# A change to a kernel

A Trainium2 kernel in raw Bass. Each change is traced through the code before it is run; then its result is given, and at the end why.

## The kernel

This version passes the check below. Parts that the changes do not touch are left out, as marked.

~~~python
import numpy as np
import concourse.bass as bass
from concourse import mybir
from contextlib import ExitStack
F32, F32R, F16 = mybir.dt.float32, mybir.dt.float32r, mybir.dt.float16
BF16, I32 = mybir.dt.bfloat16, mybir.dt.int32
ALU, ACT = mybir.AluOpType, mybir.ActivationFunctionType
AX = mybir.AxisListType
P, D = 128, 256
HEADS, HID, FEAT = 4, 256, 64
ATT = 2 * FEAT + 1
EPS = 1e-5
HALF = 5
CHUNK = 4
class Steps:
    def __init__(self, eng, sem):
        self.eng, self.sem, self.base, self.n = eng, sem, 0, 0
    def done(self, ins):
        ins.then_inc(self.sem, 1)
        self.n += 1
    def wait(self, back=0):
        self.eng.wait_ge(self.sem, self.base + (self.n - back))
    def loop(self, n, body):
# ... lines 24 to 26 left out
        if n > 1:
            with self.eng.Fori(1, n) as j:
# ... lines 29 to 34 left out
def skewed(eng, n, unroll, stages):
    def step(j, q):
        for fn, lag in stages:
            t = j * unroll + (q - lag)
            if not isinstance(t, int) or 0 <= t < n:
                fn(t, (q - lag) % unroll)
    rounds, left = n // unroll, n % unroll
    for j in range(min(2, rounds)):
        for q in range(unroll):
            step(j, q)
    if rounds > 2:
        with eng.Fori(2, rounds) as j:
            for q in range(unroll):
                step(j, q)
    for q in range(left + max(lag for _, lag in stages)):
        step(rounds, q)
def ringed(eng, n, unroll, stages):
    def step(j, q):
        for fn, lag in stages:
            t = j * unroll + (q - lag)
            if not isinstance(t, int) or 0 <= t < n:
                fn(t, (q - lag) % unroll, j + (q - lag) // unroll)
    for q in range(unroll):
        step(0, q)
    with eng.Fori(1, n // unroll) as j:
        for q in range(unroll):
            step(j, q)
    for q in range(n % unroll + max(lag for _, lag in stages)):
        step(n // unroll, q)
def after(t, k):
    return not isinstance(t, int) or t >= k
def row1(ap):
    return ap.unsqueeze(0)
def build(nc, x, src, dst, edge_weight, node_vec, W_mean, b_mean, W_ego, b_ego, W_nb, b_nb, gate_weight,
          gate_bias, W1, b1, W2, b2, A1, ab1, A2, ab2, out):
    N, E = x.shape[0], src.shape[0]
    NT = N // P
    ITER = NT // (2 * HALF)
    assert ITER * 2 * HALF == NT
    EC, ER = E // P, E % P
    ET = EC + 1
    assert ER and ET % CHUNK == 0 and ET % 2 == 0
    assert N < 1 << 16
    NCH = ET // CHUNK
    with ExitStack() as ctx:
        def sb(n, s, d=F32):
            return ctx.enter_context(nc.sbuf_tensor(n, s, d))
        def sem(n):
            return ctx.enter_context(nc.semaphore(n))
        part = [ExitStack()]
        def tmp(n, s, d=F32):
            return part[0].enter_context(nc.sbuf_tensor(n, s, d))
        def give_back():
            part[0].close()
            part[0] = ExitStack()
# ... lines 90 to 95 stand in the diff
        rec_tab = nc.dram_tensor("rec_tab", [P * ET, 4], F32).ap()
        rec_mid = nc.dram_tensor("rec_mid", [P * ET, 4], F32).ap()
        edge_tab = nc.dram_tensor("edge_tab", [ET, P, 2 * D], F32).ap()
        DIG = 256
        ident = sb("ident", [P, P])
        iota_d = sb("iota_d", [P, DIG], F16)
        iota_p = sb("iota_p", [P, 1])
        below = sb("below", [P, P])
        zero_row = sb("zero_row", [P, U])
# ... lines 105 to 134 left out
        nv = sb("nv", [P, NT + 1])
        gates = sb("gates", [P, NT + 1, 3])
# ... lines 137 to 146 left out
        earlier_back = sb("earlier_back", [P, P], F16)
        rest_back = sb("rest_back", [P, P], F16)
        ones_back = sb("ones_back", [P, P], F16)
        ident_back = sb("ident_back", [P, P], F16)
        up_back = sb("up_back", [P, P], F16)
        down_back = sb("down_back", [P, P], F16)
        in_sem = sem("inputs_loaded")
# ... lines 154 to 160 stand in the diff
        act_hop = sem("act_hop")
        pool_hop, dve_hop = sem("pool_hop"), sem("dve_hop")
        pc = [0]
        with nc.Block() as block:
            @block.sync
            def _(sp):
                n = [0]
                def load(dst_, src_):
                    sp.dma_start(dst_, src_).then_inc(in_sem, 16)
                    n[0] += 1
                sp.wait_ge(const_ready, 1)
# ... lines 172 to 177 left out
                load(nv[:, 0:NT], node_vec[0:P * NT].rearrange("(p t) -> p t", p=P))
                load(nv[:, NT:NT + 1], node_vec[N - P:N].unsqueeze(1))
# ... lines 180 to 207 left out
            def _(pool):
                g = nc.gpsimd
                hop = Steps(pool, pool_hop)
                hop.done(g.memset(ew[:, :], 0.0))
                hop.done(g.memset(zero_row[:, :], 0.0))
                hop.done(g.iota(tmp_i[:, 0, :], pattern=[[0, ET]], base=N, channel_multiplier=0))
                hop.done(g.iota(tmp_i[:, 1, :], pattern=[[0, ET]], base=0, channel_multiplier=0))
                hop.wait()
                pool.sem_inc(const_ready, 1)
# ... lines 217 to 225 left out
                hop.done(g.affine_select(out=ident[:, :], in_=ident[:, :], compare_op=ALU.not_equal, fill=1.0,
                                         base=0, pattern=[[-1, P]], channel_multiplier=1))
                hop.done(g.affine_select(out=below[:, :], in_=below[:, :], compare_op=ALU.is_gt, fill=0.0,
                                         base=0, pattern=[[1, P]], channel_multiplier=-1))
                hop.wait()
                pool.sem_inc(const_ready, 1)
            @block.scalar
            def _(act):
# ... lines 234 to 240 left out
                rest = N - P * NT
                act.dma_start(hc_tab[P * NT:N, 0, :], zero_row[0:rest, :]).then_inc(c_zeroed, 16)
                act.dma_start(hc_tab[N:N + P, :, :], zero_row[:, :].unsqueeze(1).to_broadcast([P, 2, U]))\
# ... lines 244 to 279 left out
                    st.done(v.tensor_scalar(back[:, :], forth[:, :], -1.0, None, ALU.mult))
                st.done(v.tensor_scalar(w_node[:, :, 0:256], w_node[:, :, 0:256], 0.5, None, ALU.mult))
                st.wait()
                st.done(v.tensor_copy(w_nb[:, :, 0:256], w_node[:, :, 0:256]))
                dve.wait_ge(act1, 4)
                st.done(v.tensor_tensor(w1l[:, :, :], w1f[:, :, :], w1h[:, :, :].bitcast(F32), ALU.subtract))
                st.wait()
# ... lines 287 to 293 stand in the diff
        stats = tmp("stats", [P, TEN, 6])
        mv = tmp("mv", [P, TEN, 2])
        var_s = tmp("var_s", [P, TEN])
        sd_s = tmp("sd_s", [P, TEN])
        r_s = tmp("r_s", [P, TEN])
        nb_s = tmp("nb_s", [P, TEN])
        x_in = [sem(f"x_in{s}") for s in range(2)]
        h_out = [sem(f"h_out{s}") for s in range(2)]
        o_out = [sem(f"o_out{s}") for s in range(2)]
        xt_ready, xt_copied, p_ready = sem("xt_ready"), sem("xt_copied"), sem("p_ready")
        opened = sem("opened")
        seeded, a_done, h_done, s_done = sem("seeded"), sem("a_done"), sem("h_done"), sem("s_done")
        mv_done, var_ready, sd_ready, r_done, nb_ready, o_done = (sem(n) for n in (
            "mv_done", "var_ready", "sd_ready", "r_done", "nb_ready", "o_done"))
        x_main = x[0:P * NT].rearrange("(p t) d -> p t d", p=P)
        c_main = hc_tab[0:P * NT].rearrange("(p t) two d -> p t two d", p=P)
        h_main = hc_tab[0:P * NT].rearrange("(p t) two d -> p t two d", p=P)
        o_main = out[0:P * NT].rearrange("(p t) d -> p t d", p=P)
        PAIRS = ET // 2
        rec2 = tmp("rec2", [P, ET, 4])
        CR = 12
        oh = tmp("oh", [P, CR, 2 * DIG], F16)
        hist = tmp("hist", [P, 2 * DIG])
        scan = tmp("scan", [P, 2 * DIG])
        first_at = tmp("first_at", [P, 2 * DIG])
        SR = 5
        sel = tmp("sel", [P, SR, CHUNK])
# ... lines 321 to 327 stand in the diff
        FORTH = (earlier16, rest16, ones16, ident16, earlier_up, rest_down)
        BACK = (earlier_back, rest_back, ones_back, ident_back, up_back, down_back)
        STREAMS = (FORTH, BACK)
        FOLD = P * PAIRS
# ... lines 332 to 338 stand in the diff
        RS = 16
        SLOTS = [len(range(q, ET, RS)) for q in range(RS)]
        BIG = float(1 << 20)
        ends = tmp("ends", [P, ET])
        in_head = tmp("in_head", [P, ET])
        count = tmp("count", [P, ET])
        all_one = tmp("all_one", [P, ET])
# ... lines 346 to 351 left out
        cn = [tmp(f"cn{q}", [P, U]) for q in range(RS)]
        accT = [tmp(f"accT{b}", [P, D]) for b in range(4)]
        carry = tmp("carry", [P, D])
        head_c = tmp("head_c", [P, U])
        carry_c = tmp("carry_c", [P, U])
        deg_all = tmp("deg_all", [P, 2])
        tab_ready, dve3 = sem("tab_ready"), sem("dve3")
        i_full = sem("i_full")
        xg_in = [sem(f"xg_in{q}") for q in range(RS // 2)]
        cn_out = [sem(f"cn_out{q}") for q in range(RS // 2)]
        acc_ready, turned, turned_out, prod_ready, cn_ready = (sem(n) for n in (
            "acc_ready", "turned", "turned_out", "prod_ready", "cn_ready"))
        first_turned, mask_ready, carry_ready, carry_out, head_in, fix_ready, fix_out = (sem(n) for n in (
# ... lines 365 to 386 left out
        def rounds(eng, round_):
            at = 0
            for k, (a, b) in enumerate(LOOPS):
                for j in range(at, a):
                    round_(j, None)
                with eng.Fori(a, b) as j:
                    round_(j, k)
                at = b
            for j in range(at, ITER):
                round_(j, None)
        with nc.Block() as block:
            @block.sync
            def _(sp):
                def load(j, s):
                    if later(j):
                        sp.wait_ge(a_done, j * TEN + (s + 1) * HALF - TEN)
                    sp.dma_start(X[s][:, :, :], x_main[:, bass.ds(j * TEN + s * HALF, HALF), :])\
# ... lines 404 to 410 stand in the diff
                    sp.dma_start(o_main[:, bass.ds(j * TEN + s * HALF, HALF), :], O[s][:, :, :])\
                        .then_inc(o_out[s], 16)
                def clear(j):
                    sp.dma_start(c_main[:, bass.ds(j * ZT, ZT), 0, :],
                                 zero_row[:, :].unsqueeze(1).to_broadcast([P, ZT, U])).then_inc(c_zeroed, 16)
                def half(j, s, clears):
                    if not isinstance(j, int) or j < ITER - 1:
                        load(j + 1, s)
                    elif s == 0:
                        sp.wait_ge(a_done, NT - HALF)
# ... lines 421 to 436 stand in the diff
                for s in range(2):
                    store_o(ITER - 2, s)
                    half(ITER - 1, s, False)
                for s in range(2):
                    store_o(ITER - 1, s)
                for s in range(2):
# ... lines 443 to 449 stand in the diff
                sp.wait_ge(o_out[0], 16 * ITER + 16)
            @block.gpsimd
            def _(pool):
                g = nc.gpsimd
# ... lines 454 to 475 stand in the diff
                g.dma_start(rec2[:, :, :], rec_mid.rearrange("(p t) f -> p t f", p=P)).then_inc(rec_in, 16)
                pool.wait_ge(rec_in, 16)
                sort_pass(1, rec2, rec_tab)
                flat = rec_tab.rearrange("(p t) f -> p t f", p=P)
                g.dma_start(rec[:, :, :], flat).then_inc(rec_in, 16)
                with nc.allow_non_contiguous_dma(reason="one key for each partition"):
                    g.dma_start(edge_key[0:P - 1, 0:1], flat[1:P, 0, 0:1]).then_inc(rec_in, 16)
                    g.dma_start(edge_key[1:P, 1:2], flat[0:P - 1, ET - 1, 0:1]).then_inc(rec_in, 16)
                pool.wait_ge(c_zeroed, 16 * (NT // ZT + 2))
                pool.wait_ge(tab_ready, 1)
                def index(t, q, n):
# ... lines 487 to 492 left out
                    pool.sem_inc(pool_hop, 1)
                    g.tensor_copy(e_idx[:, q:q + many, :], idx_s[:, bass.ds(t, many), :]).then_inc(i_full, many)
                def fetch(t, q, n):
                    if q % 2 == 0:
# ... lines 497 to 500 left out
                        pool.sem_inc(pool_hop, 1)
                    g.indirect_dma_start(out=xg[q % RS][:, :], out_offset=None, in_=x,
                                         in_offset=bass.IndirectOffsetOnAxis(e_idx[:, q, 0:1], 0))\
                        .then_inc(xg_in[q % RS // 2], 16)
                def put(t, q, n):
                    if q % 2 == 0:
                        pool.wait_ge(cn_ready, t + 2)
                        pool.sem_inc(pool_hop, 1)
                    g.indirect_dma_start(out=hc_halves, out_offset=bass.IndirectOffsetOnAxis(e_idx[:, q, 2:3], 0),
                                         in_=cn[q % RS][:, :], in_offset=None, bounds_check=last_half, oob_is_err=False)\
                        .then_inc(cn_out[q % RS // 2], 16)
                ringed(pool, ET, 2 * RS, [(put, 10), (index, 0), (fetch, 0)])
                for r in range(RS // 2):
                    pool.wait_ge(cn_out[r], (SLOTS[2 * r] + SLOTS[2 * r + 1]) * 16)
                g.dma_start(head_c[:, :], hc_tab[N:N + P, 0, :]).then_inc(head_in, 16)
                pool.wait_ge(fix_ready, 1)
                g.indirect_dma_start(out=hc_halves, out_offset=bass.IndirectOffsetOnAxis(fix_i[:, 0:1], 0),
                                     in_=carry_c[:, :], in_offset=None, bounds_check=last_half, oob_is_err=False)\
# ... lines 519 to 521 left out
            def _(act):
# ... lines 523 to 534 left out
                def select(k, s, w, r):
                    act.wait_ge(look_b, s + (1 + k * PAIRS))
                    if w % 2 == 0 and (k or after(s, TEN)):
                        act.wait_ge(conv_done, (r * SR + w // 2 - SR + 1 + k * NCH) * 2)
                    act.sem_inc(act_hop, 1)
# ... lines 540 to 542 left out
                def root(t0, s, n):
                    act.wait_ge(var_ready, t0 + 1)
                    a.activation(sd_s[:, s * HALF:s * HALF + n], var_s[:, s * HALF:s * HALF + n], ACT.Sqrt)\
                        .then_inc(sd_ready, 1)
                def norm(t, half, i):
                    s, k = i // HALF, i % HALF
# ... lines 549 to 551 left out
                    a.activation(O[s][:, k, :], H[s][:, k, 0:D], ACT.Identity, bias=nb_s[:, i:i + 1],
# ... lines 553 to 558 left out
                def main_part(t, q, n):
# ... lines 560 to 562 left out
                    a.activation(cn[q][:, :], bank[PRODS[q % 4]][:, 0:U], ACT.Copy, scale=row_b[:, bass.ds(t, 1)])\
# ... lines 564 to 569 left out
                def side(j, i, part):
                    now = j * TEN + i if isinstance(j, int) else None
                    for k, begin in enumerate((SORT1, SORT2)):
                        if part == 1 + k or now is not None and begin <= now < begin + PAIRS:
# ... lines 574 to 584 left out
                def round_(j, part):
                    for i in range(TEN):
                        t = j * TEN + i
                        seed(t + 1, (i + 1) % TEN)
                        if not isinstance(t, int) or t + 2 <= NT:
                            copy_x(t + 2, (i + 2) % TEN, part)
                        if later(j):
                            if i == 2:
                                root(j * 2 - 1, 1, HALF)
                            if i < HALF - 1:
                                norm(t - (TEN - 1), j * 2 - 2, i + 1)
                            elif i < TEN - 1:
                                norm(t - (TEN - 1), j * 2 - 1, i + 1)
                        if i == 7:
                            root(j * 2, 0, HALF)
                        if i == TEN - 1:
                            norm(j * TEN, j * 2, 0)
# ... lines 602 to 606 left out
                root(ITER * 2 - 1, 1, HALF)
                for k in range(1, TEN):
                    norm(NT - TEN + k, ITER * 2 - 2 + k // HALF, k)
                root(ITER * 2, 0, 1)
                norm(NT, ITER * 2, 0)
            @block.vector
            def _(dve):
                v = nc.vector
                st = Steps(dve, dve3)
                def first(t, i):
                    s, k = i // HALF, i % HALF
                    dve.wait_ge(p_ready, t + 1)
                    if after(t, TEN):
                        dve.wait_ge(o_done, t - (TEN - 1))
                        if k == 0:
                            dve.wait_ge(h_out[s], (t - i) // TEN * 16 if isinstance(t, int) else hround[0] * 16)
                    if k == 0:
                        many = HALF if not isinstance(t, int) or t < NT else 1
                        v.tensor_copy(H[s][:, 0:many, D:D + 3], gates[:, bass.ds(t, many), :])
                    v.scalar_tensor_tensor(out=H[s][:, k, 0:D], in0=bank[1 + i % 2][:, 0:D],
                                           scalar=gates[:, bass.ds(t, 1), 1], in1=X[s][:, k, :], op0=ALU.mult,
                                           op1=ALU.add).then_inc(a_done, 1)
                def add(t, i):
                    s, k = i // HALF, i % HALF
                    dve.wait_ge(a_done, t + 1)
                    v.scalar_tensor_tensor(out=H[s][:, k, 0:D], in0=bank[1 + i % 2][:, D:2 * D],
                                           scalar=gates[:, bass.ds(t, 1), 2], in1=H[s][:, k, 0:D], op0=ALU.mult,
                                           op1=ALU.add).then_inc(h_done, 1)
                def stat(t, i):
                    s, k = i // HALF, i % HALF
                    dve.wait_ge(h_done, t + 1)
                    v.bn_stats(stats[:, i, :], H[s][:, k, 0:D]).then_inc(s_done, 1)
                def variances(t_end, half, s, n):
                    dve.wait_ge(s_done, t_end)
                    dve.sem_inc(dve_hop, 1)
                    for k in range(n):
                        ins = v.bn_aggr(mv[:, s * HALF + k, :], stats[:, s * HALF + k, :])
                    ins.then_inc(mv_done, 1)
                    dve.wait_ge(mv_done, half + 1)
                    v.tensor_scalar(var_s[:, s * HALF:s * HALF + n], mv[:, s * HALF:s * HALF + n, 1], 1.0 + EPS,
                                    EPS * EPS, ALU.mult, ALU.add).then_inc(var_ready, 1)
                def scales(half, s, n):
                    sl = slice(s * HALF, s * HALF + n)
# ... lines 650 to 654 left out
                def count_tile(t, q):
                    if after(t, CR):
                        dve.wait_ge(oh_used, t - (CR - 1))
                    for d in range(2):
                        ins = v.tensor_scalar(oh[:, q, d * DIG:(d + 1) * DIG], iota_d[:, :],
                                              dig[:, d, bass.ds(t, 1)], None, ALU.is_equal)
                    ins.then_inc(oh_ready, 1)
                def first_places():
# ... lines 663 to 676 left out
                    dve.sem_inc(first_ready, 1)
# ... lines 678 to 685 left out
                def pair_digits(k, s, w):
                    if k or after(s, TEN):
                        dve.wait_ge(look_b, s - 5 + k * PAIRS)
                    for h in range(2):
                        ins = v.tensor_scalar(oh[:, w, h * DIG:(h + 1) * DIG], iota_d[:, :],
                                              dig[:, k, bass.ds(s + (w % 2 * (PAIRS - 1) + h), 1)], None, ALU.is_equal)
                    ins.then_inc(pair_ready, 1)
                def select(k, s, w):
                    dve.wait_ge(look_a, s + (1 + k * PAIRS))
                    dve.sem_inc(dve_hop, 1)
                    q = w % 2 * 2
                    v.scalar_tensor_tensor(out=junk[:, 0, w % 2, :], in0=iota_d[:, :],
                                           scalar=dig[:, k, bass.ds(s + w % 2 * (PAIRS - 1), 1)],
# ... lines 699 to 701 left out
                def convert(k, c, b, n):
                    dve.wait_ge(sel_a, c * 2 + (2 + k * PAIRS))
                    dve.wait_ge(sel_b, c * 2 + (2 + k * PAIRS))
                    dve.sem_inc(dve_hop, 1)
# ... lines 706 to 720 left out
                    if k or after(c, SR):
                        dve.wait_ge(rec_out[b], (n + k * CHUNKS_IN[b]) * 64)
# ... lines 723 to 726 left out
                    else:
                        v.tensor_copy(idx1[:, b, :], sel[:, b, :]).then_inc(idx_ready, 1)
                        dve.sem_inc(conv_done, 2)
                LEAD, LAG = 2, 1
                def sort_step(k, begin, j, i, part):
# ... lines 732 to 735 left out
                    if part == 1 + k or now is not None and begin + LAG <= now < begin + LAG + PAIRS:
                        s, w, r = pairs(j, i, begin + LAG)
                        if w % 2:
                            convert(k, r * SR + w // 2, w // 2, r)
                    if part == 1 + k or now is not None and begin <= now < begin - LEAD + PAIRS:
                        s, w, r = pairs(j, i, begin - LEAD)
                        pair_digits(k, s, w)
                    if part == 1 + k or now is not None and begin <= now < begin + PAIRS:
# ... lines 744 to 746 left out
                def tables():
# ... lines 748 to 752 left out
                    st.done(v.tensor_scalar(own_row[:, :], iota_p[:, :], 2.0, float(2 * N), ALU.mult, ALU.add))
# ... lines 754 to 757 left out
                    st.done(v.tensor_scalar(pad_neg[:, :], key, float(N), None, ALU.is_ge))
                    st.done(v.tensor_copy(idx_s[:, :, 0], rec[:, :, 1]))
                    st.done(v.tensor_scalar(idx_s[:, :, 1], key, float(N - 1), None, ALU.min))
# ... lines 761 to 793 left out
                    dve.sem_inc(tab_ready, 1)
                def shares():
# ... lines 796 to 798 left out
                    dve.sem_inc(tab_ready, 1)
                def fix_rows():
# ... lines 801 to 810 left out
                    dve.sem_inc(mask_ready, 1)
# ... lines 812 to 820 left out
                def fix_sum():
                    dve.wait_ge(head_in, 16)
                    dve.wait_ge(prod_ready, ET + 1)
                    st.done(v.tensor_tensor(head_c[:, :], bank[6][:, 0:U], head_c[:, :], ALU.add))
                    st.wait()
                    v.tensor_scalar(carry_c[:, :], head_c[:, :], deg_all[:, 1:2], None, ALU.mult).then_inc(fix_ready, 1)
                def run_sum(t, q, n):
# ... lines 828 to 832 left out
                    v.scalar_tensor_tensor(out=acc[q][:, :], in0=acc[(q - 1) % RS][:, :],
                                           scalar=same[:, bass.ds(t, 1)], in1=xg[q][:, :], op0=ALU.mult,
                                           op1=ALU.add).then_inc(acc_ready, 1)
                def side(j, i, part):
# ... lines 837 to 849 left out
                    if now == TABLES + 1:
                        shares()
                    if part == 3 or now is not None and SUMS <= now:
                        for t, k, r in tiles_of(j, i, SUMS):
                            if not isinstance(t, int) or t < ET:
                                run_sum(t, k % RS, r + k // RS)
                    if now is not None and now - FIX in (0, 2, 5):
# ... lines 857 to 863 stand in the diff
                        first(j * TEN + i, i)
                        if i == 0 and later(j):
                            stat(j * TEN - 1, TEN - 1)
                            variances(j * TEN, j * 2 - 1, 1, HALF)
                        elif i:
                            stat(j * TEN + (i - 1), i - 1)
                        add(j * TEN + i, i)
                        if i == 2 and later(j):
                            scales(j * 2 - 1, 1, HALF)
                        if i == 5:
                            variances(j * TEN + HALF, j * 2, 0, HALF)
                        if i == 7:
                            scales(j * 2, 0, HALF)
                        side(j, i, part)
                rounds(dve, round_)
                stat(NT - 1, TEN - 1)
                variances(NT, ITER * 2 - 1, 1, HALF)
                scales(ITER * 2 - 1, 1, HALF)
                hround[0] = ITER
                first(NT, 0)
                add(NT, 0)
                stat(NT, 0)
                variances(NT + 1, ITER * 2, 0, 1)
                scales(ITER * 2, 0, 1)
            @block.tensor
            def _(pe):
                t_ = nc.tensor
                def turn(t, i, jx, part=None):
                    s, k = i // HALF, i % HALF
# ... lines 893 to 914 left out
                def start_places(k):
                    pe.wait_ge(first_ready, 1)
                    if k:
                        pe.wait_ge(sel_a, PAIRS)
                        pe.wait_ge(sel_b, PAIRS)
                    for pair, places in zip(BANKS, ((first_at, first_low), (scan, hist))):
                        for b, place in zip(pair, places):
                            t_.matmul(bank[b][:, 0:DIG], ident[:, :], place[:, k * DIG:(k + 1) * DIG], start=True,
# ... lines 923 to 927 left out
                def rest(k, s, w):
                    earlier, rest_, ones, ident_, up, down = STREAMS[w % 2]
                    pe.wait_ge(sel_a, s + (1 + k * PAIRS))
                    joined(0, w, rest_, 0)
                    joined(0, w, ones, 1)
                    pe.wait_ge(sel_b, s + (1 + k * PAIRS))
                    joined(1, w, down, 1)
                    joined(1, w, ident_, 1)
                def look(k, s, w):
                    earlier, rest_, ones, ident_, up, down = STREAMS[w % 2]
                    pe.wait_ge(pair_ready, s + (1 + k * PAIRS))
# ... lines 939 to 955 left out
                def product_sum(t, q):
# ... lines 957 to 959 left out
                    for c in range(2):
                        ins = t_.matmul(bank[PRODS[q % 4]][:, 0:U], accT[q % 4][:, c * P:(c + 1) * P], w_nb[:, c, :],
# ... lines 962 to 985 left out
                def side(j, i, part):
# ... lines 987 to 991 left out
                    for k, begin in enumerate((SORT1, SORT2)):
                        if part == 1 + k or now is not None and begin <= now < begin + PAIRS:
# ... lines 994 to 1004 left out
                def round_(j, part):
                    for i in range(TEN):
                        t = j * TEN + i
                        product(t, i)
                        if not isinstance(t, int) or t + 2 <= NT:
# ... lines 1010 to 1017 left out
                product(NT, 0)
        give_back()
        US = ET // 2
        u_idx = tmp("u_idx", [P, 2, 2, 4], I32)
        u_hc = [tmp(f"u_hc{s}", [P, 4, 2 * U]) for s in range(2)]
# ... lines 1023 to 1038 left out
        u_full = sem("u_full")
        u_in = [sem(f"u_in{s}") for s in range(2)]
        u_scaled, u_gated, u_sum = sem("u_scaled"), sem("u_gated"), sem("u_sum")
        opened_s, s_seeded = sem("scores_opened"), sem("scores_seeded")
        names = ("v_stat v_mv v_var v_sd v_r v_nb v_x t_ready t_high t_low w1_ready act_hid dve_hid w2_ready "
                 "cat_ready f_ready a_ready at_read dots_done sc_done").split()
        (v_stat, v_mv, v_var, v_sd, v_r, v_nb, v_x, t_ready, t_high, t_low, w1_ready, act_hid, dve_hid, w2_ready,
         cat_ready, f_ready, a_ready, at_read, dots_done, sc_done) = (sem(n) for n in names)
        x_out = [sem(f"x_out{s}") for s in range(2)]
        f_out = [sem(f"f_out{s}") for s in range(2)]
        with nc.Block() as block:
            @block.gpsimd
            def _(pool):
                g = nc.gpsimd
                def fetch(u, s):
# ... lines 1054 to 1056 left out
                    pool.sem_inc(pool_hop, 1)
                    g.tensor_copy(u_idx[:, s, :, :], idx_s[:, bass.ds(u * 2, 2), :]).then_inc(u_full, 1)
                    pool.wait_ge(u_full, u + 1)
                    pool.sem_inc(pool_hop, 1)
                    for b in range(2):
                        g.indirect_dma_start(out=u_hc[s][:, b, :], out_offset=None, in_=hc_rows,
                                             in_offset=bass.IndirectOffsetOnAxis(u_idx[:, s, b, 1:2], 0))\
                            .then_inc(u_in[s], 16)
                        g.indirect_dma_start(out=u_hc[s][:, 2 + b, :], out_offset=None, in_=hc_rows,
                                             in_offset=bass.IndirectOffsetOnAxis(u_idx[:, s, b, 0:1], 0))\
                            .then_inc(u_in[s], 16)
                def gate(u, s):
# ... lines 1069 to 1071 left out
                    pool.sem_inc(pool_hop, 1)
                    c = u_hc[s][:, :, 0:U].rearrange("p k (t d) -> p k t d", t=3)
# ... lines 1074 to 1076 left out
                    pool.sem_inc(pool_hop, 1)
                    g.tensor_tensor(u_hc[s][:, :, P:D], u_hc[s][:, :, P:D], u_hc[s][:, :, D:U], ALU.add)\
                        .then_inc(u_gated, 1)
                skewed(pool, US, 2, [(gate, 1), (fetch, 0)])
            @block.sync
            def _(sp):
                def keep_x(u, s):
                    sp.wait_ge(v_x, u * 4 + 4)
                    sp.dma_start(edge_tab[bass.ds(u * 2, 2), :, 0:D].rearrange("b p d -> p b d"),
                                 u_x[s][:, 0:2, :]).then_inc(x_out[s], 16)
                def keep_f(u, s):
                    sp.wait_ge(f_ready, u * 2 + 2)
                    sp.dma_start(edge_tab[bass.ds(u * 2, 2), :, D:2 * D].rearrange("b p d -> p b d"),
                                 feat[s][:, :, :]).then_inc(f_out[s], 16)
                skewed(sp, US, 2, [(keep_x, 0), (keep_f, 1)])
                for s in range(2):
                    sp.wait_ge(x_out[s], US // 2 * 16)
                    sp.wait_ge(f_out[s], US // 2 * 16)
            @block.scalar
            def _(act):
                a = nc.scalar
                def root(u, s):
                    act.wait_ge(v_var, u + 1)
                    a.activation(u_sd[:, :], u_var[:, :], ACT.Sqrt).then_inc(v_sd, 1)
                def norm(u, s):
# ... lines 1102 to 1107 left out
                                     scale=u_r[:, k:k + 1]).then_inc(v_x, 1)
                def high(u, s):
                    act.wait_ge(t_ready, u + 1)
                    if after(u, 2):
                        act.wait_ge(w1_ready, u * 8 - 8)
                    for c in range(2):
                        a.activation(xh[s][:, c, :], bank[c][:, :], ACT.Copy).then_inc(t_high, 1)
                def relu(u, m):
                    act.wait_ge(w1_ready, u * 8 + (m + 1))
                    if m == 0 and after(u, 1):
                        act.wait_ge(w2_ready, u * 2)
                    a.activation(hidT[m][:, :], bank[2 + m % 2][:, :], ACT.Relu, bias=b1c[:, m:m + 1])\
                        .then_inc(act_hid, 1)
                def features(u, s, k):
                    act.wait_ge(w2_ready, u * 2 + (k + 1))
                    if after(u, 2):
                        act.wait_ge(a_ready, u * 2 - 2)
                        act.wait_ge(f_ready, u * 2 - 2)
                    for h in range(2):
                        a.activation(catT[s][:, k, h, :, :], bank[4 + k][:, h * 2 * P:(h + 1) * 2 * P]
                                     .rearrange("p (b e) -> p b e", b=2), ACT.Identity,
                                     bias=b2c[:, 2 * k + h:2 * k + h + 1]).then_inc(cat_ready, 1)
# ... lines 1130 to 1137 left out
                def seed_0(u, s):
                    seed(u, 0)
                def seed_1(u, s):
                    seed(u, 1)
                def relu_0(u, s):
                    relu(u, 0)
                def relu_2(u, s):
                    relu(u, 2)
                def relu_4(u, s):
                    relu(u, 4)
                def relu_6(u, s):
                    relu(u, 6)
                def features_0(u, s):
                    features(u, s, 0)
                def features_1(u, s):
                    features(u, s, 1)
                skewed(act, US, 2, [(relu_0, 2), (features_0, 3), (features_1, 3), (seed_0, 3), (root, 0), (relu_2, 2),
                                    (norm, 0), (relu_4, 2), (seed_1, 3), (high, 1), (relu_6, 2)])
            @block.vector
            def _(dve):
                v = nc.vector
                def stat(u, s):
                    dve.wait_ge(u_gated, u + 1)
                    if after(u, 2):
                        dve.wait_ge(v_x, u * 4 - 4)
                    dve.sem_inc(dve_hop, 1)
                    v.tensor_tensor(u_h[s][:, :, :], u_hc[s][:, :, U:U + D], u_hc[s][:, :, 0:D], ALU.add)\
                        .then_inc(u_sum, 1)
# ... lines 1166 to 1169 left out
                    dve.sem_inc(dve_hop, 1)
# ... lines 1171 to 1182 left out
                def relu(u, m):
                    dve.wait_ge(w1_ready, u * 8 + (m + 1))
                    v.tensor_scalar(hidT[m][:, :], bank[2 + m % 2][:, :], b1c[:, m:m + 1], 0.0, ALU.add, ALU.max)\
                        .then_inc(dve_hid, 1)
# ... lines 1187 to 1191 left out
                def turn_feat(u, s, part):
                    dve.wait_ge(cat_ready, u * 4 + 4)
# ... lines 1194 to 1202 left out
                def dots(u, s, b):
# ... lines 1204 to 1206 left out
                    for k in range(2):
                        o = k * (AB // 2)
                        v.scalar_tensor_tensor(out=att[:, o:o + AB // 2], in0=a1e[:, o:o + AB // 2],
                                               scalar=rec[:, bass.ds(u * 2 + b, 1), 2], in1=bank[6 + k][:, 0:AB // 2],
# ... lines 1211 to 1217 left out
                    if b:
                        dve.wait_ge(dots_done, u * 8 + 8)
                        v.tensor_copy(score[:, bass.ds(u * 2, 2), :], d_slot[:, :, :]).then_inc(sc_done, 1)
# ... lines 1221 to 1236 left out
                skewed(dve, US, 2, [(stat, 0), (relu_1, 2), (feat_0, 3), (scale, 0), (relu_3, 2), (dots_0, 3),
                                    (relu_5, 2), (low, 1), (dots_1, 3), (feat_1, 3), (relu_7, 2)])
            @block.tensor
            def _(pe):
# ... lines 1241 to 1250 left out
                def hidden(u, s, m):
                    if m == 0:
                        pe.wait_ge(t_low, u * 2 + 2)
                    if m > 1 or after(u, 1):
                        pe.wait_ge(act_hid if m % 2 == 0 else dve_hid, u * 4 + m // 2)
                    n = 0
                    for w, xx in ((w1h, xh), (w1l, xh), (w1h, xl)):
                        for c in range(2):
                            ins = t_.matmul(bank[2 + m % 2][:, :], w[:, c, m * P:(m + 1) * P], xx[s][:, c, :],
                                            start=n == 0, stop=n == 5)
                            n += 1
                    ins.then_inc(w1_ready, 1)
                def features(u, k):
                    if k == 0:
                        pe.wait_ge(act_hid, u * 4 + 4)
                        pe.wait_ge(dve_hid, u * 4 + 4)
                        if after(u, 1):
                            pe.wait_ge(cat_ready, u * 4)
                    for h in range(2):
                        for c in range(2):
                            m = 2 * (2 * k + h) + c
                            for side in range(2):
                                ins = t_.matmul(bank[4 + k][side * FEAT:(side + 1) * FEAT, h * 2 * P:(h + 1) * 2 * P],
                                                w2f[:, m, :], hidT[m][:, side * 2 * P:(side + 1) * 2 * P],
                                                start=c == 0, stop=c == 1, skip_group_check=True)
                    ins.then_inc(w2_ready, 1)
                def scores(u, s, b):
                    pe.wait_ge(cat_ready, u * 4 + 4)
                    pe.wait_ge(s_seeded, u * 4 + 2 * b + 2)
                    for k in range(2):
                        for h in range(2):
                            ins = t_.matmul(bank[6 + k][:, h * ATT:(h + 1) * ATT], catT[s][:, k, h, b, :],
                                            a1f[:, 2 * k + h, :], start=False, stop=True, skip_group_check=True)
                    ins.then_inc(a_ready, 1)
                def hidden_0(u, s):
                    hidden(u, s, 0)
                def features_0_1(u, s):
                    features(u, 0)
                    features(u, 1)
                def hidden_1(u, s):
                    hidden(u, s, 1)
                def hidden_2(u, s):
                    hidden(u, s, 2)
                def scores_0(u, s):
                    scores(u, s, 0)
                def hidden_3_4(u, s):
                    hidden(u, s, 3)
                    hidden(u, s, 4)
                def hidden_5(u, s):
                    hidden(u, s, 5)
                def scores_1(u, s):
                    scores(u, s, 1)
                def hidden_6(u, s):
                    hidden(u, s, 6)
                def hidden_7(u, s):
                    hidden(u, s, 7)
                for k in range(2):
                    ins = t_.matmul(bank[6 + k][:, 0:AB // 2], ident[:, :], ab1b[:, 0:AB // 2], start=True, stop=True)
                ins.then_inc(opened_s, 1)
                skewed(pe, US, 2, [(hidden_0, 1), (features_0_1, 2), (hidden_1, 1), (hidden_2, 1), (scores_0, 2),
                                   (hidden_3_4, 1), (turn, 0), (hidden_5, 1), (scores_1, 2), (hidden_6, 1),
                                   (hidden_7, 1)])
        give_back()
        SL = 8
        IDX = 3 * SL
        TAKEN = 16 // SL
        SLOTS = [len(range(q, ET, SL)) for q in range(SL)]
        SP2 = SL // 2
        LASTQ = (ET - 1) % SL
        Z0 = 3
        raw = tmp("raw", [P, ET, HEADS])
        w_sum = tmp("w_sum", [P, ET, HEADS])
# ... lines 1323 to 1341 left out
        (dve5, mx_ready, mxa_ready, sub_done, w_ready, den_ready, val_ready, agg_ready, pick_ready, head_used,
         tail_ready, z_ready, zst, zmv, zvar, zsd, zr, znb, zo_ready, i5_full, fix_x_in, at_ready, sums_ready,
         fvar, fsd, fnb, fo_ready, fo_out) = (sem(n) for n in (
# ... lines 1345 to 1347 left out
        er_in = [sem(f"er_in{s}") for s in range(SP2)]
        z_opened, z_seeded = sem("z_opened"), sem("z_seeded")
# ... lines 1350 to 1352 left out
        with nc.Block() as block:
            @block.sync
            def _(sp):
                def load(u, s):
                    if after(u, SP2):
                        sp.wait_ge(z_seeded, u - (SP2 - 1))
                        sp.wait_ge(val_ready, u - (SP2 - 1))
                    sp.dma_start(er[s][:, :, :], edge_tab[bass.ds(u * 2, 2)].rearrange("b p d -> p b d"))\
                        .then_inc(er_in[s], 16)
                skewed(sp, ET // 2, SP2, [(load, 0)])
            @block.gpsimd
            def _(pool):
                g = nc.gpsimd
                last = pool.to_reg(N - 1)
                pool.wait_ge(mx_ready, 1)
                g.partition_all_reduce(mxa[:, :], mx[:, :], P, bass.bass_isa.ReduceOp.max).then_inc(mxa_ready, 1)
                pool.wait_ge(at_ready, 1)
                g.indirect_dma_start(out=fix_e[:, :], out_offset=None, in_=pair_rows,
                                     in_offset=bass.IndirectOffsetOnAxis(fix_at[:, :], 0)).then_inc(fix_x_in, 16)
                def index(t, q):
# ... lines 1373 to 1378 left out
                    pool.sem_inc(pool_hop, 1)
                    g.tensor_copy(e_idx[:, q:q + many, :], idx_s[:, bass.ds(t, many), :]).then_inc(i5_full, many)
                def put(t, q):
                    pool.wait_ge(zo_ready, t + 1)
                    pool.wait_ge(i5_full, t + 1)
                    pool.sem_inc(pool_hop, 1)
                    g.indirect_dma_start(out=out, out_offset=bass.IndirectOffsetOnAxis(e_idx[:, q, 3:4], 0),
                                         in_=zo[q % SL // 2][:, q % 2, :], in_offset=None, bounds_check=last,
                                         oob_is_err=False).then_inc(zo_out[q % SL], 16)
                skewed(pool, ET, IDX, [(put, 2), (index, 0)])
                pool.wait_ge(fo_ready, 1)
                g.indirect_dma_start(out=out, out_offset=bass.IndirectOffsetOnAxis(fix_i[:, 1:2], 0),
                                     in_=fix_o[:, :], in_offset=None, bounds_check=last, oob_is_err=False)\
# ... lines 1392 to 1396 left out
            def _(act):
# ... lines 1398 to 1408 left out
                def choose(u, s):
                    if after(u, 2):
                        act.wait_ge(head_used, u * 2 - 2)
                    for k in range(2):
                        a.activation(pick[s % 2 * 2 + k][:, :], ident[:, :], ACT.Copy,
                                     scale=head_end[:, bass.ds(u * 2 + k, 1)]).then_inc(pick_ready, 1)
                def root(u, s):
                    act.wait_ge(zvar, u + 1)
                    a.activation(z_d[:, 2 * s:2 * s + 2], z_v[:, 2 * s:2 * s + 2], ACT.Sqrt).then_inc(zsd, 1)
                def norm(u, s):
# ... lines 1419 to 1425 left out
                skewed(act, ET // 2, SP2, [(root, 2), (seed, 0), (choose, 0), (norm, 3)])
# ... lines 1427 to 1432 left out
            def _(dve):
# ... lines 1434 to 1447 left out
                dve.sem_inc(at_ready, 1)
# ... lines 1449 to 1479 left out
                def weigh(u, s):
# ... lines 1481 to 1483 left out
                    dve.sem_inc(dve_hop, 1)
                    v.tensor_tensor(val[s][:, :, :].rearrange("p b (h f) -> p b h f", h=HEADS),
                                    er[s][:, :, D:2 * D].rearrange("p b (h f) -> p b h f", h=HEADS),
                                    wgt[:, bass.ds(u * 2, 2), :].unsqueeze(3).to_broadcast([P, 2, HEADS, FEAT]),
                                    ALU.mult).then_inc(val_ready, 1)
                def add(u, s):
# ... lines 1490 to 1493 left out
                    for k in range(2):
# ... lines 1495 to 1497 left out
                        v.scalar_tensor_tensor(out=agg[s][:, k, :], in0=last_, scalar=same[:, bass.ds(u * 2 + k, 1)],
# ... lines 1499 to 1503 left out
                def aggr(u, s):
                    dve.wait_ge(zst, u * 2 + 2)
                    dve.sem_inc(dve_hop, 1)
# ... lines 1507 to 1521 left out
                skewed(dve, ET // 2, SP2, [(stat, 2), (weigh, 0), (aggr, 2), (scale, 3), (add, 0), (variance, 2),
# ... lines 1523 to 1556 left out
            def _(pe):
# ... lines 1558 to 1573 left out
                skewed(pe, ET // 2, SP2, [(join, 0), (heads, 0)])
# ... lines 1575 to 1600 left out
~~~

## The check

Each version is built for the chip and then run in the instruction-level simulator with its race detector on. The run must end, and the outputs must be finite and agree with the reference within bounds. A version can fail by a data race, a semaphore race, a deadlock, NaN or inf, wrong values, a read of memory that it has not written, or a refusal by the build. The simulator fills memory that was never written with NaN and refuses most reads of bytes that still belong to an earlier tile. The race detector takes semaphore waits and drains, with what follows from them, as order. Queue order serves between TensorE's matmuls and transposes, except in the row-tile case below; on another engine it does not order a compute instruction's write after an earlier compute instruction's read, whatever the distance. It also counts as data races, when nothing orders them, two engines on one PSUM bank and 32-partition quadrant, reads included; two matmuls from different row tiles of one tiling mode into one bank and quadrant; and two Pool instructions in which different Q7 cores both read or both write the same 16 partitions, the cores being counted from each operand's start partition. A wait on an engine's compute instruction covers its earlier compute instructions. Most reads of SBUF or PSUM bytes last written under another tensor's name are refused, padding included.

## Change 1, to the kernel above

~~~diff
--- before.py
+++ after.py
@@ -90,6 +90,7 @@
         bank = [ctx.enter_context(nc.psum_tensor(f"bank{i}", [P, 512], F32)) for i in range(8)]
         U = D + P
         MULT = U + D
+        HW = D + 4
         hc_tab = nc.dram_tensor("hc_tab", [N + P, 2, U], F32).ap()
         hc_rows = hc_tab.rearrange("n two d -> n (two d)")
         hc_halves = hc_tab.rearrange("n two d -> (n two) d")
@@ -154,7 +155,7 @@
         const_ready = sem("const_ready")
         w1f = tmp("w1f", [P, 2, HEADS * HID])
         c_zeroed = sem("c_zeroed")
-        ZT = 26
+        ZT = 15
         assert NT % ZT == 0
         dve1 = sem("dve1")
         act1 = sem("act1")
@@ -287,7 +288,7 @@
         give_back()
         TEN = 2 * HALF
         X = [tmp(f"X{s}", [P, HALF, D]) for s in range(2)]
-        H = [tmp(f"H{s}", [P, HALF, U]) for s in range(2)]
+        H = [tmp(f"H{s}", [P, HALF, HW]) for s in range(2)]
         O = [tmp(f"O{s}", [P, HALF, D]) for s in range(2)]
         XR = 5
         xT = [tmp(f"xT{b}", [P, D]) for b in range(XR)]
@@ -321,7 +322,6 @@
         sel_row = tmp("sel_row", [P, SR, CHUNK])
         sel_i = tmp("sel_i", [P, SR, 2, CHUNK], I32)
         idx1 = tmp("idx1", [P, SR, CHUNK], I32)
-        rec_slot = tmp("rec_slot", [P, SR, CHUNK, 4])
         junk = tmp("junk", [P, 2, 2, DIG])
         first_low = tmp("first_low", [P, 2 * DIG])
         BANKS = ((4, 6), (5, 7))
@@ -332,7 +332,6 @@
         oh_ready, oh_used, first_ready, look_b = (sem(n) for n in "oh_ready oh_used first_ready look_b".split())
         pair_ready, look_a, sel_a, sel_b, conv_done, conv_shifted, idx_ready, folded = (sem(n) for n in (
             "pair_ready look_a sel_a sel_b conv_done conv_shifted idx_ready folded").split())
-        slot_full = sem("slot_full")
         rec_out = [sem(f"rec_out{b}") for b in range(SR)]
         rec_in = sem("rec_in")
         CHUNKS_IN = [len(range(b, NCH, SR)) for b in range(SR)]
@@ -404,7 +403,7 @@
                         .then_inc(x_in[s], 16)
                 def store(j, s):
                     sp.wait_ge(h_done, j * TEN + (s + 1) * HALF)
-                    sp.dma_start(h_main[:, bass.ds(j * TEN + s * HALF, HALF), 1, :], H[s][:, :, :])\
+                    sp.dma_start(h_main[:, bass.ds(j * TEN + s * HALF, HALF), 1, 0:HW], H[s][:, :, :])\
                         .then_inc(h_out[s], 16)
                 def store_o(j, s):
                     sp.wait_ge(o_done, j * TEN + (s + 1) * HALF)
@@ -421,16 +420,17 @@
                         sp.dma_start(X[0][:, 0, :], x[N - P:N]).then_inc(x_in[0], 16)
                     store(j, s)
                     if clears and s == 0:
-                        clear(j)
+                        clear(j + 1)
                 load(0, 0)
                 load(0, 1)
+                clear(0)
                 for s in range(2):
                     half(0, s, True)
-                with sp.Fori(1, NT // ZT) as j:
+                with sp.Fori(1, NT // ZT - 1) as j:
                     for s in range(2):
                         store_o(j - 1, s)
                         half(j, s, True)
-                with sp.Fori(NT // ZT, ITER - 1) as j:
+                with sp.Fori(NT // ZT - 1, ITER - 1) as j:
                     for s in range(2):
                         store_o(j - 1, s)
                         half(j, s, False)
@@ -443,7 +443,7 @@
                     sp.wait_ge(h_out[s], 16 * ITER)
                     sp.wait_ge(o_out[s], 16 * ITER)
                 sp.wait_ge(h_done, NT + 1)
-                sp.dma_start(hc_tab[N - P:N, 1, :], H[0][:, 0, :]).then_inc(h_out[0], 16)
+                sp.dma_start(hc_tab[N - P:N, 1, 0:HW], H[0][:, 0, :]).then_inc(h_out[0], 16)
                 sp.wait_ge(o_done, NT + 1)
                 sp.dma_start(out[N - P:N], O[0][:, 0, :]).then_inc(o_out[0], 16)
                 sp.wait_ge(h_out[0], 16 * ITER + 16)
@@ -454,22 +454,16 @@
                 last = pool.to_reg(N - 1)
                 last_half = pool.to_reg(2 * (N + P) - 1)
                 def sort_pass(k, source, table):
-                    def fill(c, b, n):
-                        if k or after(c, SR):
-                            pool.wait_ge(rec_out[b], (n + k * CHUNKS_IN[b]) * 64)
-                        pool.sem_inc(pool_hop, 1)
-                        g.tensor_copy(rec_slot[:, b, :, :].rearrange("p (s t) f -> p s t f", s=2),
-                                      source[:, :, :].rearrange("p (s t) f -> p s t f", s=2)[:, :, bass.ds(c * 2, 2), :])\
-                            .then_inc(slot_full, 1)
-                    def place(c, b, n):
-                        pool.wait_ge(slot_full, c + (1 + k * NCH))
+                    def place(c, b):
                         pool.wait_ge(idx_ready, c + (1 + k * NCH))
                         pool.sem_inc(pool_hop, 1)
                         for q in range(CHUNK):
+                            t = q // 2 * PAIRS + c * 2 + q % 2
                             g.indirect_dma_start(out=table,
                                                  out_offset=bass.IndirectOffsetOnAxis(idx1[:, b, q:q + 1], 0),
-                                                 in_=rec_slot[:, b, q, :], in_offset=None).then_inc(rec_out[b], 16)
-                    ringed(pool, NCH, SR, [(place, 1), (fill, 0)])
+                                                 in_=source[:, t, :], in_offset=None).then_inc(rec_out[b], 16)
+                    for c in range(NCH):
+                        place(c, c % SR)
                     for b in range(SR):
                         pool.wait_ge(rec_out[b], (k + 1) * CHUNKS_IN[b] * 64)
                 sort_pass(0, rec, rec_mid)
@@ -857,7 +851,7 @@
                         {0: fix_rows, 2: fix_degree, 5: fix_sum}[now - FIX]()
                 hround = [0]
                 for s in range(2):
-                    v.memset(H[s][:, :, D + 3:U], 0.0)
+                    v.memset(H[s][:, :, D + 3:HW], 0.0)
                 def round_(j, part):
                     hround[0] = j
                     for i in range(TEN):
~~~

### Trace

1. The hunks in order.
 - `HW = D + 4` is new: 260, against `U = D + P` = 384.
 - `ZT` goes from 26 to 15, the number of node tiles zeroed by one `clear`.
 - `H[s]` shrinks from `[P, HALF, U]` to `[P, HALF, HW]`.
 - `rec_slot` and the semaphore `slot_full` go.
 - `store` writes `h_main[..., 1, 0:HW]` instead of the whole half row.
 - `clear(j)` becomes `clear(j + 1)`, `clear(0)` is added before `half(0, ...)`, and both `Fori` bounds drop by one.
 - The tail store writes `hc_tab[N - P:N, 1, 0:HW]`.
 - `fill` goes. `place` becomes a Python loop whose DMAs read `source[:, t, :]` directly.
 - The `memset` on `H` covers `D + 3:HW`.

2. `ZT`: `NT` is a multiple of 10, and the passing code asserted `NT % 26 == 0`, so `NT` is a multiple of 130. With 390 as the trial value, `ITER` = 39 and `NT // ZT` = 26. For that size the assert `NT % 15 == 0` holds. `assert N < 1 << 16` bounds `NT` to at most 511, so the other candidates are 130 and 260, and neither divides by 15. The input sizes are not printed; the rest uses 390.

3. Count of clears. `clear(0)` is one. `half(0, 0, True)` issues `clear(1)`. `Fori(1, 25)` runs j = 1..24 and issues clears 2..25. The total is 26. The last one covers tiles 375..389, which ends exactly at `NT`. The second loop runs j = 25..37 with `half(j, s, False)`. After it come `store_o(37, s)` and `half(38, s, False)`, so every round is still issued once.

4. Does the pool's wait match? `pool.wait_ge(c_zeroed, 16 * (NT // ZT + 2))` asks for 16 * 28. The clears give 26 * 16 and the two scalar-queue DMAs of the first block give 2 * 16. Only the full total is waited on, so no partial completion can pass for another. `zero_row` was written in the first block under `const_ready`. `clear(0)` writes half 0 only, while `store` writes half 1, so those bytes are disjoint. Closed.

5. `place`: does `t` pick the same record as `fill` did? `fill` viewed `source` as `(s t)` with s = 2 and took `bass.ds(c * 2, 2)`. Slot q held s = q // 2 and inner index c * 2 + q % 2. The new `t = q // 2 * PAIRS + c * 2 + q % 2` is that element. For c = 0 it gives 0, 1, PAIRS, PAIRS + 1. For c = NCH - 1, c * 2 + 1 = PAIRS - 1, so the last `t` is ET - 1. In bounds.

6. With `fill` gone, what protects `idx1[:, b, :]`? `convert` keeps `dve.wait_ge(rec_out[b], (n + k * CHUNKS_IN[b]) * 64)`. For c = 5, b = 0, n = 1, pass 0, it waits for 64, which are the four DMAs of chunk 0. Chunk 5 of `place` waits `idx_ready` >= 6, produced after that wait. Each slot therefore has at most four DMAs in flight, and each wait asks for a full count. In pass 1, chunk 0 waits for `CHUNKS_IN[0] * 64`, and no pass 1 increment of `rec_out[0]` can come before it. Closed for data and semaphores.

7. Is `source` stable while DMAs read it? `rec` comes from the earlier block. Its next printed write is `g.dma_start(rec[:, :, :], flat)`, after the pass-end waits on every `rec_out[b]`. `rec2` is loaded and followed by `pool.wait_ge(rec_in, 16)` before `sort_pass(1, rec2, rec_tab)`. The Trainium skill on DMA says that the full completion count, and not a shared queue, shows that the data has landed; both places wait for full counts. The removed `slot_full` had waits only inside `place`, so no printed wait is orphaned.

8. `H`: the printed writes are `0:D` by `first` and `add`, `D:D + 3` by the copy of gates, and `D + 3:HW` by the memset. That fills all 260 columns before `h_done` releases `store`. The shapes are [P, 5, 260] on both sides, and [P, 260] on both sides of the tail store. The tail waits for the earlier `h_out` counts. SBUF only shrinks. Closed on the SBUF side.

9. Who writes columns 260..383 of half 1 in `hc_tab` for rows 0..N-1? Before, `store` wrote all 384, with zeros from D + 3. Now `store` and the tail store stop at 260. `clear` writes half index 0 only. The scalar-queue DMA on `hc_tab[P * NT:N, 0, :]` is half 0 as well, and the one on `hc_tab[N:N + P, :, :]` covers only the extra rows. `put` uses `hc_halves` at an index from `e_idx[:, q, 2:3]`, with rows `cn` of U columns for the sums, which the rest of the code places in half 0. So 124 floats of each node row have no printed writer.

10. Are those bytes read? The third block has `u_hc[s]` as `[P, 4, 2 * U]` and gathers with `out=u_hc[s][:, b, :]` and `in_=hc_rows`, where `hc_rows` is `n (two d)`, 768 wide. Every gather therefore moves whole rows, including row columns 644..767, which are half 1 columns 260..383. The padded edges use at most row N - 1 through `ALU.min`, so they read such rows too. The first trip, u = 0, already does it four times.

11. Do those values reach arithmetic? The printed readers take `U:U + D` and `0:U` of `u_hc`. Gates start at `MULT = U + D`, and only three are stored from there. The lines in `gate` that read them are left out. Columns 644..767 have no printed arithmetic reader, so the results stay finite if the DMA is let through. The gather itself, however, is a read of DRAM that the kernel has not written. The check lists such a read as a failure, and the fill there is NaN. The Trainium skill does not say whether a DMA's own read of unwritten DRAM is tolerated.

12. Weighing. The sort, the clears and the semaphores close. The riskiest access is the full-row gather from `hc_rows` after the row was narrowed to `HW`. Its bytes are unwritten on every schedule, and the first fetch of the third block meets them. The remaining doubt is whether the simulator lets copied but unused filler pass. The forecast is a failure as a read of never-written memory, with moderate confidence.

Verdict before the run: it reads memory that it has not written, or goes out of bounds (chance of passing: 37 in 100).

### Result

The version produced NaN or inf.

~~~text
NonfiniteError: hc_tab has 15872 nan elements, 16.145833333333336% of the runs that the gather moves
~~~

## Trying a fix

Step 9 found it, with steps 10 and 11: `hc_tab` lacks half 1 columns `HW:U`. One gather of 128 rows gives 128 * 124 = 15872, and 124 / 768 is 16.1458 percent. Zeros must fill these columns in every node row, tail rows included; `H` stays narrow.

~~~diff
--- before.py
+++ after.py
@@ -413,4 +413,7 @@
                     sp.dma_start(c_main[:, bass.ds(j * ZT, ZT), 0, :],
                                  zero_row[:, :].unsqueeze(1).to_broadcast([P, ZT, U])).then_inc(c_zeroed, 16)
+                    sp.dma_start(c_main[:, bass.ds(j * ZT, ZT), 1, HW:U],
+                                 zero_row[:, 0:U - HW].unsqueeze(1).to_broadcast([P, ZT, U - HW]))\
+                        .then_inc(c_zeroed, 16)
                 def half(j, s, clears):
                     if not isinstance(j, int) or j < ITER - 1:
@@ -424,4 +427,5 @@
                 load(0, 0)
                 load(0, 1)
+                sp.dma_start(hc_tab[P * NT:N, 1, HW:U], zero_row[0:N - P * NT, 0:U - HW]).then_inc(c_zeroed, 16)
                 clear(0)
                 for s in range(2):
@@ -476,5 +480,5 @@
                     g.dma_start(edge_key[0:P - 1, 0:1], flat[1:P, 0, 0:1]).then_inc(rec_in, 16)
                     g.dma_start(edge_key[1:P, 1:2], flat[0:P - 1, ET - 1, 0:1]).then_inc(rec_in, 16)
-                pool.wait_ge(c_zeroed, 16 * (NT // ZT + 2))
+                pool.wait_ge(c_zeroed, 16 * (2 * (NT // ZT) + 3))
                 pool.wait_ge(tab_ready, 1)
                 def index(t, q, n):
~~~

Each `clear` now zeroes the missing 124 columns too, and one DMA serves rows `P * NT` to N - 1. The bytes adjoin but do not overlap those of `store`. The total on `c_zeroed` becomes 2 * (NT // ZT) + 3 increments of 16, which the pool's wait now asks for in full. The new risks are a left-out wait on `c_zeroed` and a later fault that the NaN hid; both look small. Chance of passing: 86 in 100.

The patched version passed the check.

The pass confirms that zeroing the missing columns cures the fault; the patched version was not run on a chip. `H` and both stores stay narrow. The price is one more DMA in each of the 26 `clear` calls and one for the tail, all of which the pool's wait on `c_zeroed` now counts: 55 increments of 16 in all, against 28 before the patch. No left-out wait on that count showed up as a fault. No printed arithmetic reads these columns, so the zeros only give the gather written bytes to move. The three hunks were run only together.

## Why change 1 failed

The rule comes from the check and the message: DRAM that was never written holds NaN, and a gather that moves it is refused, even where no arithmetic uses it. The passing kernel was protected by the `memset` of `D + 3:U` and by stores of the full half row.

On a chip, likely only the checker objects (not run): the printed arithmetic reads `0:U` and `U:U + D`, and three gate columns are stored from `MULT`. Two stretches of `gate` are left out.

The trace in hindsight. The cause forecast was right; the message words it as NaN in the gathered bytes. Steps 9 and 10 decided it.

The result settles the doubt of step 11: such a copy is not tolerated. It also settles the trial size of step 2, since the build got past `assert NT % ZT == 0`, which of 130, 260 and 390 only 390 meets.

Step 4 rested partly on a left-out line for the second scalar-queue increment. Step 9 guessed that `put` stays in half 0, and step 11 had left-out lines of `gate`. The patched version keeps the `ZT` of 15 and the direct `place`, so its pass covers them too, with the clears now doubled.

To carry over. When a store into a DRAM table is narrowed, compare its width with what every later read of the table moves, a gather's whole rows included, and find who writes the remaining columns, even if no arithmetic uses them.
